# A change to a kernel

A Trainium2 kernel in raw Bass. Each change is traced through the code before it is run; then its result is given, and at the end why.

## The inputs

From the reference program:

~~~python
kernel_name = 'mk_early_fusion_d2_tok_img256_r4_02622d'
~~~

The reference program's inputs, by name, type and shape:

~~~text
x: float32 [8, 3, 64, 64]
txt: float32 [8, 77, 64]
L0_tok_ln1_g: float32 [192]
L0_tok_ln1_b: float32 [192]
L0_tok_W1: float32 [192, 64]
L0_tok_b1: float32 [64]
L0_tok_ln2_g: float32 [64]
L0_tok_ln2_b: float32 [64]
L0_tok_Wp1: float32 [64, 64]
L0_tok_bp1: float32 [64]
L0_tok_lnp_g: float32 [64]
L0_tok_lnp_b: float32 [64]
L0_tok_Wp2: float32 [64, 64]
L0_tok_bp2: float32 [64]
L0_attn_ln_g: float32 [64]
L0_attn_ln_b: float32 [64]
L0_attn_w_qkv: float32 [64, 768]
L0_attn_w_out: float32 [256, 64]
L0_attn_b_out: float32 [64]
L0_attn_res_kernel: float32 [8, 1, 33, 1]
L0_ffn_Wr: float32 [64, 8]
L0_ffn_br: float32 [8]
L0_ffn_ln_g: float32 [8, 64]
L0_ffn_ln_b: float32 [8, 64]
L0_ffn_W1: float32 [8, 64, 256]
L0_ffn_b1: float32 [8, 256]
L0_ffn_W2: float32 [8, 256, 64]
L0_ffn_b2: float32 [8, 64]
L1_attn_e: float32 [4, 512, 64]
L1_attn_p: float32 [512, 64]
L1_attn_ln_scale: float32 [64]
L1_attn_W_q: float32 [8, 64, 64]
L1_attn_W_k: float32 [8, 64, 64]
L1_attn_W_v: float32 [8, 64, 64]
L1_attn_W_o: float32 [64, 512]
L1_attn_gamma: float32 [1, 8, 1, 1]
L1_ffn_sW1: float32 [64, 64]
L1_ffn_sb1: float32 [64]
L1_ffn_sW2: float32 [64, 128]
L1_ffn_sb2: float32 [128]
L1_ffn_sW3: float32 [128, 64]
L1_ffn_sb3: float32 [64]
L1_ffn_eW1: float32 [4, 64, 128]
L1_ffn_eb1: float32 [4, 128]
L1_ffn_eW2: float32 [4, 128, 64]
L1_ffn_eb2: float32 [4, 64]
L1_ffn_eW3: float32 [4, 64, 64]
L1_ffn_eb3: float32 [4, 64]
L1_ffn_gW: float32 [64, 4]
L1_ffn_gb: float32 [4]
~~~

## The kernel

This version passes the check below. Parts that the changes do not touch are left out, as marked.

~~~python
import itertools
from contextlib import ExitStack
import numpy as np
import concourse.bass as bass
from concourse import mybir
F32 = mybir.dt.float32
F32R = mybir.dt.float32r
ALU = mybir.AluOpType
ACT = mybir.ActivationFunctionType
AX = mybir.AxisListType
B = 8
D = 64
NI = 64
NX = 77
COPIES = 3
N = COPIES * NI + NX
# ... lines 17 to 20 left out
NL = LM - ZL + 1
U = NI + NX + 1
UT = U // 2
BP = B // 2
KP = 96
UL = U + KP
H = 8
DH = 32
SC = DH ** -0.5
TAPS = 33
HALO = TAPS // 2
T0W = (COPIES - 1) * NI + UT + HALO
T1C = (COPIES - 1) * NI + UT - HALO
CW = 304
# ... lines 35 to 41 stand in the diff
E0 = 8
EH = 256
E1 = 4
ROOT = float(np.sqrt(ZL))
SIG = 11.0 / 16.0
N_S = -3.5 * SIG
S_D = 27.0 / 32.0
# ... lines 49 to 88 left out
W_P1, W_P2, W_QKV, W_S1, W_S2, W_E1, W_Q, W_K, W_VT, W_OT, W_F1 = (
    0, 64, 128, 1664, 1728, 1856, 2368, 2880, 3392, 3904, 4416)
W_W = 4416 + E0 * EH
QKV = 3 * H * DH
# ... lines 93 to 97 left out
def program(nc, xpatch, txt, w1, ln1, vec, mat, wide, const, taps, out):
    with ExitStack() as ctx:
        def sb(name, shape, dt=F32):
            return ctx.enter_context(nc.sbuf_tensor(name, shape, dt))
        sems = {}
        def sem(name):
            if name not in sems:
                sems[name] = nc.alloc_semaphore(name=name)
            return sems[name]
# ... lines 107 to 110 left out
        PS = ctx.enter_context(nc.psum_tensor("PS", [128, 8, 512], F32))
        CO = sb("CO", [128, C_W])
        VE = sb("VE", [128, V_W])
        MA = sb("MA", [128, W_Q])
        MF = sb("MF", [128, E0 * EH])
        MQ = sb("MQ", [128, 2 * H * D])
        HALVES = (slice(0, D), slice(D, 128))
        WI = sb("WI", [128, X_W])
        ident = CO[:, C_ID:C_ID + 128]
        NG = sb("NG", [128, H + 2])
        FB1 = sb("FB1", [128, 2 * E0])
        WU = sb("WU", [1, 3])
        ZK = sb("ZK", [128, 512], F32R)
        CD = sb("CD", [128, D])
        WV = sb("WV", [128, H * D])
        WQ = sb("WQ", [128, H * D])
        W2 = sb("W2", [128, 2, H, D])
# ... lines 128 to 135 stand in the diff
        def fs(name, shape, dt=F32):
            return first.enter_context(nc.sbuf_tensor(name, shape, dt))
        TP = fs("TP", [128, H, T0W + N - T1C])
        HU = fs("HU", [128, BP, U])
        XL = fs("XL", [128, BP, U])
        MV = fs("MV", [D, W_F1 - W_VT])
        HX = fs("HX", [128, BP, U])
        XAP = fs("XAP", [128, BP, UL])
        def spin(n, bank=7, low=0):
            for _ in range(n):
                if low:
                    nc.tensor.matmul(PS[low:128, bank, 0:256], ZK[:, 0:128 - low].bitcast(F32), ZK[:, 0:256].bitcast(F32),
                                     start=True, stop=True)
                else:
                    nc.tensor.matmul(PS[:, bank, :], ZK[:, 0:128], ZK[:, :], start=True, stop=True)
# ... lines 151 to 154 left out
        S = ExitStack()
        def ts(name, shape, dt=F32):
            return S.enter_context(nc.sbuf_tensor(name, shape, dt))
# ... lines 158 to 183 left out
        with nc.Block() as block:
            @block.sync
            def _(sp):
# ... lines 187 to 191 left out
                sp.dma_start(MA[:, 0:W_QKV], mat[:, 0:W_QKV]).then_inc(sem("token_mats"), 16)
                sp.dma_start(HU[:, :, NI:NI + NX], txt.rearrange("f (b n) -> f b n", b=BP)).then_inc(sem("text"), 16)
                sp.dma_start(MA[:, W_QKV:W_Q], mat[:, W_QKV:W_Q]).then_inc(sem("mats"), 16)
# ... lines 195 to 208 left out
            def _(act):
# ... lines 210 to 214 left out
                def centred(k, dst, src, rows):
                    act.wait_ge(sem("w_sum"), k + 1)
                    nc.scalar.mul(MN[0:rows, k:k + 1], MN[0:rows, k:k + 1], 1.0 / D).then_inc(sem("w_mean"), 1)
                    act.wait_ge(sem("w_mean"), k + 1)
                    nc.scalar.activation(dst[:, :], src, ACT.Identity, bias=MN[0:rows, k:k + 1]).then_inc(sem("w_cent"), 1)
# ... lines 220 to 222 left out
                nc.scalar.mul(V3[:, 1:2], VE[:, V_BA:V_BA + 1], (GRP - 1.0) / GRP).then_inc(sem("third"), 1)
                centred(0, WCA, W1A[:, :], 128)
                nc.scalar.mul(WGA[:, :], WCA[:, :], G1A[:, 0:1]).then_inc(sem("w_prep"), 1)
                centred(1, WCB, W1B[:, :], D)
                nc.scalar.mul(WGB[:, :], WCB[:, :], G1B[:, 0:1]).then_inc(sem("w_prep"), 1)
# ... lines 228 to 236 left out
                nc.scalar.copy(CB[:, 0:1], PS[:, 3, 0:1]).then_inc(sem("b1"), 1)
# ... lines 238 to 244 left out
                nc.scalar.mul(PG1[:, :], PC1[:, :], VE[:, V_G2:V_G2 + 1]).then_inc(sem("p1_prep"), 1)
                act.wait_ge(sem("bp1_mm"), 1)
                nc.scalar.copy(CB[:, 1:2], PS[:, 6, 0:1]).then_inc(sem("bp1"), 1)
# ... lines 248 to 258 left out
                for c in range(2):
                    act.wait_ge(sem("a_cent"), c + 1)
                    nc.scalar.activation(AQ[:, c, :], PS[:, 1 + c, 0:2 * U], ACT.Square).then_inc(sem("a_sq"), 1)
# ... lines 262 to 274 left out
                for c in range(2):
                    s = slice(2 * c, 2 * c + 2)
                    act.wait_ge(sem("a_norm"), c + 1)
                    nc.scalar.activation(XAP[:, s, 0:U - 1],
                                         A2[:, c, :].rearrange("p (b n) -> p b n", b=2)[:, :, 0:U - 1], ACT.Identity,
                                         scale=VE[:, V_GA:V_GA + 1], bias=VE[:, V_BA:V_BA + 1])
                    act.wait_ge(sem("a_pooled"), c + 1)
                    nc.scalar.activation(XAP[:, s, one + 1:one + 90], PL[:, s, 1:90], ACT.Identity, scale=V3[:, 0:1],
                                         bias=VE[:, V_BA:V_BA + 1])
                    nc.scalar.activation(XAP[:, s, one:one + 1], PL[:, s, 0:1], ACT.Identity, scale=V3[:, 0:1],
                                         bias=V3[:, 1:2])
                act.wait_ge(sem("wides"), 16)
                nc.scalar.mul(NG[:, :], WI[:, X_GAM:X_GAM + H + 2], -1.0)
            @block.gpsimd
            def _(pool):
# ... lines 290 to 296 stand in the diff
                pool.wait_ge(sem("text"), 16)
                pool.wait_ge(sem("stream"), 1)
                nc.gpsimd.tensor_scalar(HX[:, :, :], HU[:, :, :], VE[:, V_BO:V_BO + 1], None, ALU.add)
            @block.tensor
            def _(pe):
# ... lines 302 to 304 left out
                spin(8)
# ... lines 306 to 381 left out
            def _(dve):
                v = nc.vector
                dve.wait_ge(sem("w1_in"), 80)
                v.tensor_reduce(MN[:, 0:1], W1A[:, :], AX.X, ALU.add, negate=True).then_inc(sem("w_sum"), 1)
                v.tensor_reduce(MN[0:D, 1:2], W1B[:, :], AX.X, ALU.add, negate=True).then_inc(sem("w_sum"), 1)
                dve.wait_ge(sem("p_mean"), 1)
                v.tensor_tensor(XC0[:, :], XA0[:, :], PS[:, 0, :], ALU.subtract).then_inc(sem("p_cent"), 1)
                v.tensor_tensor(XC1[:, :], XA1[:, :], PS[0:D, 0, :], ALU.subtract).then_inc(sem("p_cent"), 1)
                dve.wait_ge(sem("token_mats"), 16)
                v.tensor_reduce(MN[:, 2:3], MA[:, W_P1:W_P1 + D], AX.X, ALU.add, negate=True).then_inc(sem("w_sum"), 1)
# ... lines 392 to 409 left out
                for c in range(2):
                    dve.wait_ge(sem("a_sq"), c + 1)
                    v.tensor_copy(AC[:, c, :], PS[:, 1 + c, 0:2 * U]).then_inc(sem("a_kept"), 1)
# ... lines 413 to 419 left out
                for c in range(2):
                    dve.wait_ge(sem("a_spread"), c + 1)
                    v.tensor_tensor(A2[:, c, :], AC[:, c, :], PS[:, 5 + c, 0:2 * U], ALU.mult).then_inc(sem("a_norm"), 1)
# ... lines 423 to 427 left out
                    v.tensor_reduce(PL[:, s, 21:22], a2[:, :, NI - 2:NI], AX.X, ALU.add).then_inc(sem("a_ends"), 1)
# ... lines 429 to 445 left out
        def within(name, rows, n):
            own = flat[0:rows, places[name] - sizes[name]:places[name]]
# ... lines 448 to 468 left out
        def logits(p, weights, n, bank=LOGITS):
# ... lines 470 to 494 left out
        def high_weights(p, n, bank):
            return nc.scalar.copy(WT[0:2 * n, p, :], PS[0:2 * n, bank, 0:NP])
        def low_weights(p, n, bank):
            return nc.vector.tensor_tensor(WT[32:32 + 2 * n, p, :], PS[0:2 * n, bank, 0:NP], WT[0:2 * n, p, :], ALU.subtract)
        def router_read(dve, tag, bias, n):
# ... lines 500 to 507 left out
            nc.vector.tensor_reduce(RM[:, 0, :], L, AX.X, ALU.max).then_inc(sem(tag + "_read"), 1)
# ... lines 509 to 511 left out
        def router_dve(dve, tag, n, gates):
# ... lines 513 to 534 left out
            if gates:
# ... lines 536 to 538 left out
                v.tensor_tensor(D_, T, wide(RM[:, 2, :]), ALU.subtract).then_inc(sem(tag + "_gsub"), 1)
# ... lines 540 to 617 left out
        S = ExitStack()
        QM = ts("QM", [128, 2, UL])
        KM = ts("KM", [128, 2, UL])
        VU = ts("VU", [128, 3, 2, H * DH])
        M3 = ts("M3", [NL, 2, 4])
        E3 = ts("E3", [NL, H, U])
        Z3 = ts("Z3", [NL, 4, H])
        P3 = ts("P3", [128, 2, H, NL])
        M1 = ts("M1", [UT, 4, 4])
        E1_ = ts("E1_", [UT, H, 2, NL])
        P1 = ts("P1", [UT, 2 * H, NL])
        Z1 = ts("Z1", [UT, 3, 2 * H])
        PT = ts("PT", [128, 2, H, U])
# ... lines 631 to 637 stand in the diff
        DD = ts("DD", [NL, 2, 4, NL])
        EE = ts("EE", [NL, 2, 2 * H, NL])
        MX = ts("MX", [NL, 4, 4])
# ... lines 641 to 660 stand in the diff
            return W_QKV + b % 2 * QKV
        def bank(b, x):
            return x + 4 if b == 0 else x
        def value_bank(b):
            return 3 if b else 5
        def quad(b, rows, width):
            return PS[0:rows, bank(b, 0):bank(b, 0) + 4, 0:width]
        with nc.Block() as block:
            @block.tensor
            def _(pe):
                def project(b):
                    if b > 1:
# ... lines 673 to 691 stand in the diff
                        pe.wait_ge(sem("f_pt"), 2)
                    pe.wait_ge(sem("f_q"), upto(b, 1, 1))
                    pe.wait_ge(sem("f_k"), upto(b, 1, 1))
# ... lines 695 to 697 left out
                    for hh in range(2):
                        for r in range(4):
                            rows = slice(32 * r, 32 * r + 32)
                            last = nc.tensor.matmul(PS[0:NL, bank(b, r), hh * U:(hh + 1) * U], QM[rows, hh, U:U + NL],
                                                    KM[rows, hh, 0:U], start=True, stop=True)
# ... lines 703 to 726 left out
                def weigh(b):
                    pe.wait_ge(sem("f_p3"), upto(b, 2, 2))
                    for hh in range(2):
                        for t in range(2):
                            for r in range(4):
                                h = 4 * hh + r
                                last = nc.tensor.matmul(PS[32 * r:32 * r + 32, bank(b, 0), hh * NL:(hh + 1) * NL],
                                                        VU[:, b % 3, t, h * DH:(h + 1) * DH], P3[:, t, h, :],
                                                        start=t == 0, stop=t == 1, skip_group_check=True)
                    last.then_inc(sem("f_wt"), 1)
                def turn_weighed(b):
                    pe.wait_ge(sem("f_wx"), upto(b, 1, 1))
                    for hh in range(2):
                        last = nc.tensor.transpose(PS[0:NL, bank(b, 1), hh * 128:(hh + 1) * 128], WX[:, hh, :], ident)
                    last.then_inc(sem("f_w"), 1)
# ... lines 742 to 753 stand in the diff
                            e = 2 * g + half
                            last = nc.tensor.matmul(PS[32 * g:32 * g + 32, TAIL, half * EH:(half + 1) * EH],
                                                    VE[0:D, V_FB + e:V_FB + e + 1].broadcast_to([D, 32]),
                                                    MF[0:D, e * EH:(e + 1) * EH], start=True, stop=True, skip_group_check=True)
                    last.then_inc(sem("fb1_mm"), 1)
                def ffn_bias_turned():
                    pe.wait_ge(sem("fb1_row"), 1)
                    for k in range(4):
                        last = nc.tensor.matmul(PS[:, TAIL, 4 * k:4 * k + 4], rows[:, k * 128:(k + 1) * 128], ident[:, 0:128:32],
                                                start=True, stop=True)
                    last.then_inc(sem("fb1_col"), 1)
                def value_out():
                    for h in range(H):
                        for o in range(2):
                            last = nc.tensor.matmul(PS[o * D:(o + 1) * D, TAIL + 1, h * D:(h + 1) * D],
# ... lines 769 to 774 stand in the diff
                        pe.wait_ge(sem("fb1"), 1)
                        pe.wait_ge(sem("wvo"), 1)
# ... lines 777 to 789 stand in the diff
                            pe.wait_ge(sem("f_st"), upto(b, STEPS, 2 * it - 1 + q))
                        else:
                            pe.wait_ge(sem("f_y0"), upto(b, 2, q + 1))
# ... lines 793 to 801 stand in the diff
                        pe.wait_ge(sem("f_u"), upto(b, 1, 1))
                        pe.wait_ge(sem("f_pt"), upto(b, 2, 2))
# ... lines 804 to 808 left out
                    for c, h in heads:
                        nc.tensor.matmul(PS[c:c + 32, TAIL + hh, 0:COPIES * NI], UU[:, b % 2, h, :],
                                         PT[:, b % 2, h, 0:NI].unsqueeze(1).broadcast_to([128, COPIES, NI]),
                                         start=True, stop=False, skip_group_check=True)
# ... lines 813 to 833 left out
                def centred():
                    pe.wait_ge(sem("f_pt"), upto(B - 1, 2, 2))
# ... lines 836 to 911 left out
                def scores(p):
# ... lines 913 to 916 left out
                    for g in range(4):
                        o, hh = divmod(g, 2)
                        for r in range(4):
                            rows = slice(32 * r, 32 * r + 32)
# ... lines 921 to 923 left out
                def sums(i):
                    pe.wait_ge(sem("n_a"), i + 1)
                    for h in range(H):
                        c = i * H + h
                        last = nc.tensor.matmul(PS[KP:128, SUMS, c // DH * NL:(c // DH + 1) * NL],
# ... lines 929 to 934 stand in the diff
                scores(0)
                proj(1, 1)
# ... lines 937 to 943 left out
                spin(2, SCORES, 96)
# ... lines 945 to 953 left out
                spin(2, SCORES, 96)
# ... lines 955 to 960 left out
                weigh(0)
                sums(7)
# ... lines 963 to 969 stand in the diff
                attend(B - 1, 0)
                attend(B - 1, 1)
                pe.wait_ge(sem("d_step"), 1)
                spin(2, NORMS)
                out_proj(B - 1)
                spin(4, NORMS)
# ... lines 976 to 978 left out
                pe.wait_ge(sem("d_squared"), BP)
                variances(BP - 1, 1, KT * (BP - 1)).then_inc(sem("d_var"), 1)
# ... lines 981 to 986 stand in the diff
                                  ).then_inc(sem("f_q"), 1)
                def exps3(b, first=0, end=H):
                    act.wait_ge(sem("f_m3"), upto(b, 1, 1))
                    for h in range(first, end):
                        r, hh = h % 4, h // 4
                        last = nc.scalar.activation(E3[:, h, :], PS[0:NL, bank(b, r), hh * U:(hh + 1) * U], ACT.Exp,
# ... lines 993 to 995 left out
                def exps1(b, k):
# ... lines 997 to 1001 left out
                    for r in (2 * k, 2 * k + 1):
                        for hh in range(2):
                            for t in range(2):
                                h, c = 4 * hh + r, (2 * hh + t) * NL
                                last = nc.scalar.activation(E1_[:, h, t, :], PS[0:UT, r, c:c + NL], ACT.Exp,
# ... lines 1007 to 1009 left out
                def turned3(b):
                    for t in range(2):
                        act.wait_ge(sem("f_t3"), upto(b, 2, t + 1))
                        src = PS[0:UT, bank(b, 2 * t):bank(b, 2 * t) + 2, 0:4 * NL]
                        dst = P3[0:UT, t, :, :].rearrange("p (k g) n -> p k (g n)", k=2)
                        nc.scalar.mul(dst, src, CO[0:UT, C_KW + t:C_KW + t + 1]).then_inc(sem("f_p3"), 1)
# ... lines 1016 to 1023 stand in the diff
                        act.wait_ge(sem("f_out"), upto(b - 1, 1, 1))
                    nc.scalar.copy(OC[:, :, :], PS[:, TAIL:TAIL + 2, 0:N]).then_inc(sem("f_oo"), 1)
                def weighed(b):
                    act.wait_ge(sem("f_wt"), upto(b, 1, 1))
                    nc.scalar.copy(WX[:, :, :], PS[:, bank(b, 0), 0:2 * NL].rearrange("p (k n) -> p k n", k=2)
# ... lines 1029 to 1033 left out
                def prepared(e):
                    if e == 0:
                        act.wait_ge(sem("fb1_mm"), 1)
                    if e == 10:
                        act.wait_ge(sem("wvo_mm"), 1)
                        nc.scalar.copy(WV[:, :], PS[:, TAIL + 1, :]).then_inc(sem("wvo"), 1)
                    elif e < E0:
                        own = slice(e * EH, (e + 1) * EH)
                        nc.scalar.mul(MF[:, own], MF[:, own], VE[:, V_FG + e:V_FG + e + 1])
                    elif e == 8:
                        nc.scalar.copy(SEL[:, :], CO[:, C_SEL:C_SEL + E0 * D])
                    else:
                        nc.scalar.mul(CD[:, :], CO[:, C_DROP:C_DROP + D], VE[:, V_LS:V_LS + 1]).then_inc(sem("cd"), 1)
                def opened(b):
                    if b > 1:
# ... lines 1049 to 1063 stand in the diff
                            else:
# ... lines 1065 to 1071 stand in the diff
                        if b == 0 and it == 0:
                            exps1(0, 1)
                        for k in (2 * it, 2 * it + 1):
                            for piece in PREPARED.get(k, ()) if b == 0 else ():
                                prepared(piece)
                            if b and k == 4:
# ... lines 1078 to 1083 stand in the diff
                            if b == B - 1:
                                for work in NORM.get(k, ()):
                                    work()
# ... lines 1087 to 1103 left out
                def weights_kept(k):
# ... lines 1105 to 1107 left out
                    else:
                        dst = (WR_[:, :, :, :].rearrange("p w h d -> p (w h d)"), W2[:, 0, :, :].rearrange("p h d -> p (h d)"),
# ... lines 1110 to 1115 left out
                def copied(p, part):
# ... lines 1117 to 1120 left out
                    dst = QL[:, p % 3, 2 * part:2 * part + 2, :, :]
                    if part:
                        nc.scalar.copy(dst, src).then_inc(sem("n_qk"), 1)
                    else:
                        nc.scalar.mul(dst, src, SC).then_inc(sem("n_qk"), 1)
# ... lines 1126 to 1158 left out
                act.wait_ge(sem("n_pad"), PADS)
# ... lines 1160 to 1162 left out
                act.wait_ge(sem("n_rck"), 1)
# ... lines 1164 to 1172 left out
            def _(pool):
                def normal1(b):
                    pool.wait_ge(sem("f_z1"), upto(b, 2, 2))
                    pool.wait_ge(sem("f_e10"), upto(b, 1, 1))
                    if b:
                        pool.wait_ge(sem("f_t1"), upto(b - 1, 2, 2))
# ... lines 1179 to 1194 stand in the diff
                    p, own = i // 2, slice(i % 2 * H, (i % 2 + 1) * H)
                    pool.wait_ge(sem("n_zr"), p + 1)
                    pool.wait_ge(sem("n_e0"), p + 1)
                    nc.gpsimd.tensor_tensor(AA[0:NL, i, :, 0:NL], EE[:, p % 2, own, :],
                                            ZR[:, p % 2, own].unsqueeze(2).broadcast_to([NL, H, NL]),
# ... lines 1200 to 1202 left out
                nc.gpsimd.memset(VU[D:128, :, :, :], 0.0).then_inc(sem("n_pad"), 1)
                pool.wait_ge(sem("n_pad"), 1)
                nc.gpsimd.memset(SL[:, :], 0.0).then_inc(sem("n_slide"), 1)
# ... lines 1206 to 1212 stand in the diff
                    pool.wait_ge(sem("n_pad"), k + 2)
                for i in range(B):
# ... lines 1215 to 1218 left out
            def _(dve):
                v = nc.vector
                def key(b):
                    dve.wait_ge(sem("f_pk"), upto(b, 1, 1))
                    v.tensor_copy(KM[:, :, :], PS[:, bank(b, 2), 0:2 * UL].rearrange("p (j n) -> p j n", j=2)
                                  ).then_inc(sem("f_k"), 1)
                def value(b):
                    dve.wait_ge(sem("f_v"), upto(b, 1, 1))
# ... lines 1227 to 1235 left out
                def top1(b):
                    dve.wait_ge(sem("f_s1"), upto(b, 1, 1))
                    for k in range(2):
                        own = slice(2 * k, 2 * k + 2)
                        v.tensor_reduce(M1[:, own, :], PS[0:UT, own, 0:4 * NL].rearrange("p r (g n) -> p r g n", g=4), AX.X,
                                        ALU.max, negate=True).then_inc(sem("f_m1x"), 1)
                def total3(b):
                    dve.wait_ge(sem("f_e3"), upto(b, 1, 1))
                    v.tensor_reduce(Z3[:, 0, :], E3[:, :, 0:NI], AX.X, ALU.add).then_inc(sem("f_z3"), 1)
# ... lines 1245 to 1266 left out
                def small(b):
                    dve.wait_ge(sem("f_w"), upto(b, 1, 1))
                    dve.wait_ge(sem("f_r3"), upto(b, 1, 1))
                    v.tensor_tensor(AA[0:NL, b, :, SMALL], PS[0:NL, bank(b, 1), 0:H * DH].rearrange("p (g n) -> p g n", g=H),
                                    Z3[:, 2, :].unsqueeze(2).broadcast_to([NL, H, DH]), ALU.mult).then_inc(sem("f_w0"), 1)
                def residual(b):
                    own = HX[HALVES[b % 2], b // 2, :]
# ... lines 1274 to 1306 left out
                        normalised(p, p).then_inc(sem("d_done"), 1)
                NORM = {2: (kept_early,), 7: (inverted,), 10: (ranked_first,),
# ... lines 1309 to 1322 stand in the diff
                                        inverse1(b + 1)
# ... lines 1324 to 1331 stand in the diff
                            if b == 0 and k == 3:
                                dve.wait_ge(sem("fb1_mm"), 1)
                                v.tensor_copy(rows, PS[:, TAIL, :]).then_inc(sem("fb1_row"), 1)
                            if b == 0 and k == 5:
                                dve.wait_ge(sem("fb1_col"), 1)
                                v.tensor_tensor(FB1[:, :].rearrange("p (g k) -> p g k", k=4),
                                                PS[:, TAIL, 0:2 * E0].rearrange("p (k g) -> p g k", g=4),
# ... lines 1339 to 1352 left out
                def shifted(i):
                    dve.wait_ge(sem("n_score"), i + 1)
                    v.tensor_reduce(MX[:, :, :], score, AX.X, ALU.max, negate=True).then_inc(sem("n_max"), 1)
# ... lines 1356 to 1392 left out
                sums = PS[KP:128, SUMS, 0:B * H // DH * NL].rearrange("p (g n) -> p g n", n=NL)
                dve.wait_ge(sem("n_sums"), B)
                v.tensor_reduce(CX[:, 0:1], sums[:, :, 1:NL], AX.XY, ALU.max).then_inc(sem("n_top"), 1)
                v.tensor_reduce(CX[:, 1:2], sums[:, :, 0], AX.X, ALU.max).then_inc(sem("n_top"), 1)
                dve.wait_ge(sem("n_top"), 2)
                v.scalar_tensor_tensor(out=CX[:, 2:3], in0=CX[:, 1:2], scalar=1.0 / ROOT, in1=CX[:, 0:1],
                                       op0=ALU.mult, op1=ALU.max).then_inc(sem("n_top"), 1)
                dve.wait_ge(sem("n_top"), 3)
# ... lines 1401 to 1407 stand in the diff
                v.tensor_scalar(RCK[:, :], RC[:, :], SIG, None, ALU.mult).then_inc(sem("n_rck"), 1)
                for b in range(B):
# ... lines 1410 to 1415 left out
        WT = sb("WT", [128, BP, NP], F32R)
        WG = sb("WG", [128, BP, NP])
# ... lines 1418 to 1422 left out
        S = ExitStack()
        PAIRS = E0 // 2
        STEPS, LAG, HOLD = BP * PAIRS, 2, 4
# ... lines 1426 to 1464 left out
        with nc.Block() as block:
            @block.tensor
            def _(pe):
# ... lines 1468 to 1569 left out
                def scores(b, m):
# ... lines 1571 to 1574 left out
                    for t in range(2 if m < LAST else 1):
# ... lines 1576 to 1581 left out
                        else:
                            for j in range(2):
                                for r, c in diagonal:
                                    last = nc.tensor.matmul(PS[HALVES[c], 1 + r, 0:NP], ZT[HALVES[r], b, 32 - 32 * j:96 - 32 * j],
                                                            PR[HALVES[r], b % 2, 2 * c + j, :], start=j == 0, stop=j == 1,
                                                            skip_group_check=True)
                        last.then_inc(sem("d_s"), 1)
                def weigh(b, m):
# ... lines 1590 to 1594 left out
                    for k in range(2 if m < LAST else 1):
                        need(pe, ("d_e", 10 * b + 2 * m + (k + 1 if m < LAST else 2)))
                        h = (m + 4 * k) * D
                        for r, t in diagonal:
                            last = nc.tensor.matmul(PS[HALVES[t], ACC[r], 0:NP],
                                                    VM[HALVES[r], b % 2, t, h:h + D] if m < LAST else VR[HALVES[r], b % 2, t, :],
                                                    EX[HALVES[r], n, k, t, :], start=m == k == 0, stop=m == LAST,
                                                    skip_group_check=True)
# ... lines 1603 to 1692 left out
            def _(act):
# ... lines 1694 to 1717 left out
                def values(n):
                    need(act, ("d_v", n + 1), ("d_pv", UNITS * (n - 1)))
                    nc.scalar.copy(VM[:, n % 2, :, :], PS[:, MADE:MADE + 2, :]).then_inc(sem("d_vm"), 1)
# ... lines 1721 to 1755 left out
                for s in range(STEPS):
# ... lines 1757 to 1768 left out
                    if s == LAG - 1:
                        for p in range(BP):
                            need(act, ("r_turned", p + 1), ("clear", 2))
                            nc.scalar.copy(WG[0:E0, p, :], PS[0:E0, 4 + p, 0:NP]).then_inc(sem("r_high"), 1)
# ... lines 1773 to 1789 left out
                own, other = HALVES[(B - 1) % 2], HALVES[B % 2]
                nc.scalar.copy(RU[own, :], RS[other, :]).then_inc(sem("d_turn"), 1)
            @block.vector
            def _(dve):
# ... lines 1794 to 1911 left out
                v.tensor_tensor(mine, RS[HALVES[o], :], mine, ALU.add).then_inc(sem("d_own"), 1)
                need(dve, ("d_own", B), ("d_turn", B))
                v.tensor_tensor(mine, RU[HALVES[o], :], mine, ALU.add).then_inc(sem("d_res"), 1)
            @block.gpsimd
            def _(pool):
# ... lines 1917 to 1925 left out
                def residual(b):
                    i, o = divmod(b, 2)
                    mine, own, other = HT[HALVES[o], i, 0:N], HALVES[o], HALVES[1 - o]
                    need(pool, ("d_acc", b + 1))
                    nc.gpsimd.tensor_tensor(mine, RS[own, :], mine, ALU.add).then_inc(sem("d_own"), 1)
                    pool.wait_ge(sem("d_own"), b + 1)
                    nc.gpsimd.tensor_copy(RU[own, :], RS[other, :]).then_inc(sem("d_turn"), 1)
                    pool.wait_ge(sem("d_turn"), b + 1)
                    nc.gpsimd.tensor_tensor(mine, RU[own, :], mine, ALU.add).then_inc(sem("d_res"), 1)
# ... lines 1935 to 1963 left out
        S = ExitStack()
# ... lines 1965 to 1983 left out
        for use in ORDER:
# ... lines 1985 to 1992 left out
        with nc.Block() as block:
# ... lines 1994 to 2127 left out
            def _(act):
# ... lines 2129 to 2142 left out
                def gate(p, q):
# ... lines 2144 to 2147 left out
                    nc.scalar.copy(GB[:, p % 2, q, :, :], PS[:, bank:bank + 2, 0:NP]).then_inc(sem("g_act"), 1)
# ... lines 2149 to 2184 left out
                for k in range(2):
                    need(act, filled("turn", k))
                    for m in range(2):
                        high_weights(2 * k + m, E1, banks("turn", k) + m).then_inc(sem("k_high"), 1)
# ... lines 2189 to 2302 left out
~~~

## The check

Each version is built for the chip and then run in the instruction-level simulator with its race detector on. The run must end, and the outputs must be finite and agree with the reference within bounds. A version can fail by a data race, a semaphore race, a deadlock, NaN or inf, wrong values, a read of memory that it has not written, or a refusal by the build. The simulator fills memory that was never written with NaN and refuses most reads of bytes that still belong to an earlier tile.

## Change 1, to the kernel above

~~~diff
--- before.py
+++ after.py
@@ -35,7 +35,9 @@
 NP = 270
 TT = 90
 NT = 3
-SW = NL + DH
+NW = 96
+SW = NW + DH
+TURNS = [[(j, (j + m) % 4) for j in range(4)] for m in range(4)]
 ITERS = 6
 EPS = 1e-5
 PF = 192
@@ -128,8 +130,10 @@
         WR_ = sb("WTURN", [128, 2, H // 2, D])
         MM = sb("MM", [128, H // 2 * D])
         SEL = sb("SEL", [128, E0 * D], F32R)
-        RC = sb("RC", [NL, 1])
-        RCK = sb("RCK", [NL, 1])
+        WQH = sb("WQH", [128, QKV], F32R)
+        WQL = sb("WQL", [128, QKV], F32R)
+        RC = sb("RC", [128, 1])
+        RCK = sb("RCK", [128, 1])
         HT = sb("HT", [128, B // 2, NP])
         AA = sb("AA", [128, B, H, SW])
         first = ExitStack()
@@ -290,7 +294,7 @@
                 nc.gpsimd.memset(ZK[:, :].bitcast(F32), 0.0).then_inc(sem("idle_tile"), 1)
                 pool.wait_ge(sem("idle_tile"), 1)
                 for k, pad in enumerate((HU[:, :, U - 1:U], XAP[:, :, U - 1:U + 1], XAP[:, :, U + NL:UL], HT[:, :, N:NP],
-                                         AA[D:128, :, :, :])):
+                                         AA[:, :, :, :])):
                     nc.gpsimd.memset(pad, 0.0).then_inc(sem("zeroed"), 1)
                     pool.wait_ge(sem("zeroed"), k + 1)
                 pool.wait_ge(sem("w1_in"), 80)
@@ -631,7 +635,7 @@
         ST = ts("ST", [128, 2, H, SW])
         NN = ts("NN", [128, H, SW])
         STD = ts("STD", [128, 3 * 8 * KP])
-        SA, TD = (STD[0:NL, k * H * SW:(k + 1) * H * SW].rearrange("p (h n) -> p h n", h=H) for k in range(2))
+        SA, TD = (STD[:, k * H * SW:(k + 1) * H * SW].rearrange("p (h n) -> p h n", h=H) for k in range(2))
         UU = ts("UU", [128, 2, H, DH])
         OC = ts("OC", [128, 2, N])
         QL = STD[:, :].rearrange("p (s j b n) -> p s j b n", s=3, j=4, b=2)
@@ -641,20 +645,21 @@
         ZZ = ts("ZZ", [NL, 2, 3, 2 * H])
         ZR = ts("ZR", [NL, 2, 2 * H])
         CX = ts("CX", [DH, 3])
-        CT = ts("CT", [NL, 1])
+        CT = ts("CT", [128, 1])
         CG = ts("CG", [DH, DH])
-        ON = ts("ON", [DH, NL])
+        ON = ts("ON", [DH, 128])
         SL = ts("SL", [NL, 2 * DH - 1])
         WX = ts("WX", [128, 2, NL])
+        XS = ts("XS", [128, UL], F32R)
         SCORES, PROJ, PINV, TAIL = 0, (4, 7), 4, 6
         rows = HU[:, :, :].rearrange("p b n -> p (b n)")[:, 0:2 * EH]
         SUMS, TOPS = 3, 4
         NORMS = 3
-        PADS = 6
+        PADS = 2
         STEPS = 2 * ITERS
         heads4 = lambda x: x.rearrange("p (g n) -> p g n", g=4)
         by_row = lambda x: x.rearrange("p (k r) n -> p r k n", k=2)
-        SMALL = slice(NL, SW)
+        SMALL = slice(NW, SW)
         def upto(b, n, k):
             return b * n + k
         def qkv(b):
@@ -673,19 +678,30 @@
                         pe.wait_ge(sem("f_pt"), upto(b - 1, 2, 2))
                     elif b:
                         pe.wait_ge(sem("f_e1"), 2)
+                    if b > 1:
+                        pe.wait_ge(sem("f_xl"), b - 1)
                     for j in range(4):
-                        last = nc.tensor.matmul(PS[:, bank(b, 1 + j // 2), (j % 2) * UL:(j % 2 + 1) * UL],
-                                                MA[:, qkv(b) + j * 128:qkv(b) + (j + 1) * 128], XAP[:, b // 2, :],
-                                                start=True, stop=True)
+                        dst = PS[:, bank(b, 1 + j // 2), (j % 2) * UL:(j % 2 + 1) * UL]
+                        if b > 1:
+                            nc.tensor.matmul(dst, WQH[:, j * 128:(j + 1) * 128], XS[:, :], start=True, stop=False)
+                            last = nc.tensor.matmul(dst, WQL[:, j * 128:(j + 1) * 128], XS[:, :], start=False, stop=True)
+                        else:
+                            last = nc.tensor.matmul(dst, MA[:, qkv(b) + j * 128:qkv(b) + (j + 1) * 128], XAP[:, b // 2, :],
+                                                    start=True, stop=True)
                         if j % 2:
                             last.then_inc(sem("f_pk" if j == 3 else "f_pq"), 1)
                 def values(b):
                     if b == 0:
                         pe.wait_ge(sem("f_q"), 1)
                     for t in range(2):
-                        last = nc.tensor.matmul(PS[0:UT, value_bank(b), t * 256:(t + 1) * 256],
-                                                XAP[:, b // 2, t * UT:(t + 1) * UT],
-                                                MA[:, qkv(b) + 512:qkv(b) + 768], start=True, stop=True)
+                        dst = PS[0:UT, value_bank(b), t * 256:(t + 1) * 256]
+                        if b > 1:
+                            x = XS[:, t * UT:(t + 1) * UT]
+                            nc.tensor.matmul(dst, x, WQH[:, 512:768], start=True, stop=False)
+                            last = nc.tensor.matmul(dst, x, WQL[:, 512:768], start=False, stop=True)
+                        else:
+                            last = nc.tensor.matmul(dst, XAP[:, b // 2, t * UT:(t + 1) * UT],
+                                                    MA[:, qkv(b) + 512:qkv(b) + 768], start=True, stop=True)
                     last.then_inc(sem("f_v"), 1)
                 def scores3(b):
                     if b == 1:
@@ -742,12 +758,17 @@
                 def turn1(b):
                     pe.wait_ge(sem("f_p1"), upto(b, 1, 1))
                     pe.wait_ge(sem("f_w0"), upto(b, 1, 1))
-                    for h in range(H):
+                    for q in range(2):
                         for t in range(2):
-                            c = h % 2 * U + t * UT
-                            last = nc.tensor.transpose(PS[0:NL, h // 2, c:c + UT], P1[:, 2 * h + t, :], ident[0:UT, 0:UT])
-                        if h % 4 == 3:
-                            last.then_inc(sem("f_t1"), 1)
+                            for m in range(3):
+                                w = min(32, NL - 32 * m)
+                                for k, g in TURNS[m]:
+                                    h = 4 * q + k
+                                    c = h % 2 * U + t * UT
+                                    last = nc.tensor.matmul(PS[32 * g:32 * g + w, h // 2, c:c + UT],
+                                                            P1[:, 2 * h + t, 32 * m:32 * m + w], ident[0:UT, 0:UT],
+                                                            start=True, stop=True, skip_group_check=True)
+                        last.then_inc(sem("f_t1"), 1)
                 def ffn_bias():
                     for half in range(2):
                         for g in range(4):
@@ -769,6 +790,11 @@
                                                     MV[:, M_VT + h * D:M_VT + (h + 1) * D],
                                                     MV[:, M_OT + h * D:M_OT + (h + 1) * D], start=True, stop=True)
                     last.then_inc(sem("wvo_mm"), 1)
+                def blanks(bank):
+                    for k, g in TURNS[3]:
+                        nc.tensor.matmul(PS[32 * g:32 * g + 32, bank, k * SW:(k + 1) * SW], ZK[:, 0:32].bitcast(F32),
+                                         ZK[:, 0:SW].bitcast(F32),
+                                         start=True, stop=True)
                 def start(b):
                     pe.wait_ge(sem("f_w0"), upto(b, 1, 1))
                     if b == 1:
@@ -777,13 +803,20 @@
                     if b > 1:
                         pe.wait_ge(sem("f_res"), upto(b - 2, 3, 3))
                     for q in range(2):
-                        for h in range(4 * q, 4 * q + 4):
-                            last = nc.tensor.matmul(PS[0:NL, TAIL + q, h % 4 * SW:(h % 4 + 1) * SW],
-                                                    AA[:, b, h, 0:NL], AA[:, b, h, :], start=True, stop=True)
+                        blanks(TAIL + q)
+                        for m in range(3):
+                            for k, g in TURNS[m]:
+                                last = nc.tensor.matmul(PS[32 * g:32 * g + 32, TAIL + q, k * SW:(k + 1) * SW],
+                                                        AA[:, b, 4 * q + k, 32 * m:32 * m + 32], AA[:, b, 4 * q + k, :],
+                                                        start=True, stop=True)
                         last.then_inc(sem("f_m0"), 1)
+                    if b == 0:
+                        pe.wait_ge(sem("n_rck"), 1)
+                        blanks(PINV)
+                        blanks(PINV + 1)
                 def step(b, it, n):
                     for q in range(2):
-                        c0 = NL if n and it == ITERS - 1 else 0
+                        c0 = NW if n and it == ITERS - 1 else 0
                         if n:
                             pe.wait_ge(sem("f_n"), upto(b, STEPS, 2 * it + q + 1))
                         elif it:
@@ -793,9 +826,11 @@
                             if b:
                                 pe.wait_ge(sem("f_st"), upto(b - 1, STEPS, STEPS - 1 + q))
                         x = NN if n else ST[:, b % 2, :, :]
-                        for h in range(4 * q, 4 * q + 4):
-                            last = nc.tensor.matmul(PS[0:NL, PINV + q, h % 4 * SW + c0:(h % 4 + 1) * SW],
-                                                    x[:, h, 0:NL], x[:, h, c0:SW], start=True, stop=True)
+                        for m in range(3):
+                            for k, g in TURNS[m]:
+                                h = 4 * q + k
+                                last = nc.tensor.matmul(PS[32 * g:32 * g + 32, PINV + q, k * SW + c0:(k + 1) * SW],
+                                                        x[:, h, 32 * m:32 * m + 32], x[:, h, c0:SW], start=True, stop=True)
                         last.then_inc(sem("f_m2" if n else "f_m1"), 1)
                 def attend(b, hh):
                     if hh == 0:
@@ -929,6 +964,8 @@
                                                 SL[:, DH - 1 - c % DH:2 * DH - 1 - c % DH], AA[0:NL, i, h, 0:NL],
                                                 start=c == 0, stop=c == B * H - 1, skip_group_check=True)
                     last.then_inc(sem("n_sums"), 1)
+                for k in range(4):
+                    spin(1, k)
                 proj(0, 0)
                 proj(0, 1)
                 proj(1, 0)
@@ -963,7 +1000,7 @@
                 turn_weighed(0)
                 pe.wait_ge(sem("n_diag"), 1)
                 pe.wait_ge(sem("n_ones"), 1)
-                nc.tensor.matmul(PS[0:NL, TOPS, 0:DH], ON[:, :], CG[:, :], start=True, stop=True).then_inc(sem("n_tops"), 1)
+                nc.tensor.matmul(PS[:, TOPS, 0:DH], ON[:, :], CG[:, :], start=True, stop=True).then_inc(sem("n_tops"), 1)
                 start(0)
                 for b in range(B):
                     body(b)
@@ -981,6 +1018,10 @@
                 spin(6, NORMS)
             @block.scalar
             def _(act):
+                def high(b):
+                    if b > 2:
+                        act.wait_ge(sem("f_v"), upto(b - 1, 1, 1))
+                    nc.scalar.copy(XS[HALVES[b % 2], :], XAP[HALVES[b % 2], b // 2, :]).then_inc(sem("f_xh"), 1)
                 def query(b):
                     act.wait_ge(sem("f_pq"), upto(b, 1, 1))
                     nc.scalar.mul(QM[:, :, :], PS[:, bank(b, 1), 0:2 * UL].rearrange("p (j n) -> p j n", j=2), SC
@@ -1016,8 +1057,8 @@
                 def turned1(b):
                     for s in range(2):
                         act.wait_ge(sem("f_t1"), upto(b, 2, s + 1))
-                        nc.scalar.copy(PT[0:NL, b % 2, 4 * s:4 * s + 4, :].rearrange("p (k g) n -> p k (g n)", k=2),
-                                       PS[0:NL, 2 * s:2 * s + 2, 0:2 * U]).then_inc(sem("f_pt"), 1)
+                        nc.scalar.copy(PT[:, b % 2, 4 * s:4 * s + 4, :].rearrange("p (k g) n -> p k (g n)", k=2),
+                                       PS[:, 2 * s:2 * s + 2, 0:2 * U]).then_inc(sem("f_pt"), 1)
                 def attended(b):
                     act.wait_ge(sem("f_o"), upto(b, 2, 2))
                     if b:
@@ -1049,15 +1090,15 @@
                         act.wait_ge(sem("f_u"), upto(b - 2, 1, 1))
                     for q in range(2):
                         act.wait_ge(sem("f_m0"), upto(b, 2, q + 1))
-                        both = heads4(PS[0:NL, TAIL + q, 0:4 * SW])
-                        nc.scalar.mul(ST[0:NL, b % 2, 4 * q:4 * q + 4, 0:NL], both[:, :, 0:NL], RCK[:, 0:1])
-                        nc.scalar.copy(ST[0:NL, b % 2, 4 * q:4 * q + 4, SMALL], both[:, :, SMALL]).then_inc(sem("f_y0"), 1)
+                        both = heads4(PS[:, TAIL + q, 0:4 * SW])
+                        nc.scalar.mul(ST[:, b % 2, 4 * q:4 * q + 4, 0:NW], both[:, :, 0:NW], RCK[:, 0:1])
+                        nc.scalar.copy(ST[:, b % 2, 4 * q:4 * q + 4, SMALL], both[:, :, SMALL]).then_inc(sem("f_y0"), 1)
                 def closed(b):
                     act.wait_ge(sem("f_st"), upto(b, STEPS, STEPS))
-                    nc.scalar.mul(UU[0:NL, b % 2, :, :], ST[0:NL, b % 2, :, SMALL], RC[:, 0:1]).then_inc(sem("f_u"), 1)
+                    nc.scalar.mul(UU[:, b % 2, :, :], ST[:, b % 2, :, SMALL], RC[:, 0:1]).then_inc(sem("f_u"), 1)
                 def body(b):
                     for it in range(ITERS):
-                        c0 = NL if it == ITERS - 1 else 0
+                        c0 = NW if it == ITERS - 1 else 0
                         for q in range(2):
                             if it:
                                 act.wait_ge(sem("f_st"), upto(b, STEPS, 2 * it - 1 + q))
@@ -1065,7 +1106,7 @@
                                 act.wait_ge(sem("f_y0"), upto(b, 2, q + 1))
                                 if b:
                                     act.wait_ge(sem("f_td"), upto(b - 1, STEPS, STEPS - 1 + q))
-                            nc.scalar.mul(SA[:, 4 * q:4 * q + 4, c0:SW], ST[0:NL, b % 2, 4 * q:4 * q + 4, c0:SW], S_D
+                            nc.scalar.mul(SA[:, 4 * q:4 * q + 4, c0:SW], ST[:, b % 2, 4 * q:4 * q + 4, c0:SW], S_D
                                           ).then_inc(sem("f_sa"), 1)
                         if b and it == 0:
                             closed(b - 1)
@@ -1078,6 +1119,8 @@
                                 attended(b - 1)
                             if b == 0 and k == 3:
                                 turned1(0)
+                            if k == 5 and b + 2 < B:
+                                high(b + 2)
                             front = FRONT if b else FIRST
                             if b + 1 < B and k in front:
                                 front[k](b + 1)
@@ -1179,16 +1222,37 @@
                     nc.gpsimd.tensor_tensor(P1[:, :, :], E1_[:, :, :, :].rearrange("p h t n -> p (h t) n"),
                                             Z1[:, 2, :].unsqueeze(2).broadcast_to([UT, 2 * H, NL]),
                                             ALU.mult).then_inc(sem("f_p1"), 1)
+                def own_weights(o):
+                    return MA[HALVES[o], W_QKV + o * QKV:W_QKV + (o + 1) * QKV]
+                def high_weights(o):
+                    nc.gpsimd.tensor_copy(WQH[HALVES[o], :], own_weights(o)).then_inc(sem("f_wh"), 1)
+                    pool.wait_ge(sem("f_wh"), o + 1)
+                def low_weights(o):
+                    nc.gpsimd.tensor_tensor(WQL[HALVES[o], :], own_weights(o), WQH[HALVES[o], :], ALU.subtract).then_inc(sem("f_wl"), 1)
+                    pool.wait_ge(sem("f_wl"), o + 1)
+                def low(b):
+                    own, other = HALVES[b % 2], HALVES[1 - b % 2]
+                    pool.wait_ge(sem("f_xh"), b - 1)
+                    nc.gpsimd.tensor_tensor(XS[other, :], XAP[own, b // 2, :], XS[own, :], ALU.subtract).then_inc(sem("f_xl"), 1)
+                    pool.wait_ge(sem("f_xl"), b - 1)
                 def body(b):
                     for it in range(ITERS):
-                        c0 = NL if it == ITERS - 1 else 0
+                        c0 = NW if it == ITERS - 1 else 0
                         for q in range(2):
                             pool.wait_ge(sem("f_sa"), upto(b, STEPS, 2 * it + q + 1))
                             pool.wait_ge(sem("f_n"), upto(b, STEPS, 2 * it + q + 1))
                             nc.gpsimd.tensor_tensor(TD[:, 4 * q:4 * q + 4, c0:SW], SA[:, 4 * q:4 * q + 4, c0:SW],
-                                                    NN[0:NL, 4 * q:4 * q + 4, c0:SW], ALU.subtract).then_inc(sem("f_td"), 1)
+                                                    NN[:, 4 * q:4 * q + 4, c0:SW], ALU.subtract).then_inc(sem("f_td"), 1)
                         if b == 0 and it == 0:
                             normal1(0)
+                        if it in (1, 2, 3, 5) and b + 2 < B:
+                            pool.wait_ge(sem("f_td"), upto(b, STEPS, 2 * it + 2))
+                        if b == 0 and it in (1, 2):
+                            high_weights(it - 1)
+                        if b == 0 and it in (3, 5):
+                            low_weights(it // 4)
+                        if b + 2 < B and it == (5 if b == 0 else 3):
+                            low(b + 2)
                         if b + 1 < B and it == 4:
                             normal1(b + 1)
                 def normalised(i):
@@ -1206,7 +1270,7 @@
                 pool.wait_ge(sem("n_slide"), 1)
                 nc.gpsimd.tensor_copy(SL[:, DH - 1:DH], CO[0:NL, C_DV:C_DV + 1]).then_inc(sem("n_slide"), 1)
                 nc.gpsimd.memset(ON[:, :], 1.0).then_inc(sem("n_ones"), 1)
-                pads = [P3[D:128, :, :, :], ST[D:128, :, :, :], NN[D:128, :, :], PT[D:128, :, :, :], UU[D:128, :, :, :]]
+                pads = [P3[D:128, :, :, :]]
                 pool.wait_ge(sem("n_slide"), 2)
                 for k, pad in enumerate(pads):
                     nc.gpsimd.memset(pad, 0.0).then_inc(sem("n_pad"), 1)
@@ -1309,14 +1373,14 @@
                         11: (rescaled, lambda: ranked(dve, "d", EARLY, NORMS, 1))}
                 def body(b):
                     for it in range(ITERS):
-                        c0 = NL if it == ITERS - 1 else 0
+                        c0 = NW if it == ITERS - 1 else 0
                         for n in range(2):
                             for q in range(2):
                                 own = slice(4 * q, 4 * q + 4)
                                 if n == 0:
                                     dve.wait_ge(sem("f_m1"), upto(b, STEPS, 2 * it + q + 1))
-                                    v.scalar_tensor_tensor(out=NN[0:NL, own, :], in0=ST[0:NL, b % 2, own, :], scalar=N_S,
-                                                           in1=heads4(PS[0:NL, PINV + q, 0:4 * SW]),
+                                    v.scalar_tensor_tensor(out=NN[:, own, :], in0=ST[:, b % 2, own, :], scalar=N_S,
+                                                           in1=heads4(PS[:, PINV + q, 0:4 * SW]),
                                                            op0=ALU.mult, op1=ALU.add).then_inc(sem("f_n"), 1)
                                     if b and b + 1 < B and it == 4 and q == 0:
                                         total1(b + 1)
@@ -1324,8 +1388,8 @@
                                 else:
                                     dve.wait_ge(sem("f_m2"), upto(b, STEPS, 2 * it + q + 1))
                                     dve.wait_ge(sem("f_td"), upto(b, STEPS, 2 * it + q + 1))
-                                    v.scalar_tensor_tensor(out=ST[0:NL, b % 2, own, c0:SW],
-                                                           in0=heads4(PS[0:NL, PINV + q, 0:4 * SW])[:, :, c0:SW],
+                                    v.scalar_tensor_tensor(out=ST[:, b % 2, own, c0:SW],
+                                                           in0=heads4(PS[:, PINV + q, 0:4 * SW])[:, :, c0:SW],
                                                            scalar=S_M, in1=TD[:, own, c0:SW],
                                                            op0=ALU.mult, op1=ALU.add).then_inc(sem("f_st"), 1)
                             k = 2 * it + n
@@ -1401,7 +1465,7 @@
                 v.tensor_scalar(CG[:, :], ident[0:DH, 0:DH], CX[:, 2:3], None, ALU.mult).then_inc(sem("n_diag"), 1)
                 small(0)
                 dve.wait_ge(sem("n_tops"), 1)
-                v.tensor_reduce(CT[:, :], PS[0:NL, TOPS, 0:DH], AX.X, ALU.max).then_inc(sem("n_top"), 1)
+                v.tensor_reduce(CT[:, :], PS[:, TOPS, 0:DH], AX.X, ALU.max).then_inc(sem("n_top"), 1)
                 dve.wait_ge(sem("n_top"), 4)
                 v.reciprocal(RC[:, :], CT[:, :]).then_inc(sem("n_rc"), 1)
                 dve.wait_ge(sem("n_rc"), 1)
~~~

### Trace

1. Hunks in order.
 - Constants: `NW = 96`, `SW = NW + DH` (128), and `TURNS`, which places row block m of head j in quadrant (j+m)%4.
 - `WQH`, `WQL` [128, 768] F32R; `RC`, `RCK` to 128 rows.
 - The `zeroed` memset covers all of `AA`; `SA`, `TD` get 128 rows of `STD`.
 - `CT`, `ON` widened; `XS` [128, 238] F32R; `PADS = 2`; `SMALL` starts at 96.
 - `project` and `values`: b > 1 uses two F32R matmuls per output, with a wait on `f_xl`.
 - `turn1` writes rotated blocks to banks 0-3; `blanks`; `start` and `step` are rotated, on banks 6, 7 and 4, 5; new wait on `n_rck`.
 - Four spins on banks 0-3; TOPS matmul to 128 rows.
 - ACT: `high`, and 128-row `turned1`, `opened`, `closed` and `SA`.
 - Pool: weight splits, `low`, `f_td` waits; four pads removed. DVE: 128-row operands.

2. Shapes. `XAP[:, s, one + 1:one + 90]` plus `one` gives 90 columns. With the zero column at U this suggests NL = 91, although the values of `LM` and `ZL` in its definition are left out. Every printed use needs only 64 < NL ≤ 96, which the pad `XAP[:, :, U + NL:UL]` with UL = U + 96 supports. 4*SW = 512 fp32 is exactly one 2 KiB bank. `TD` ends at 2*8*128 = 2048, inside `STD`'s 2304.

3. Does the rotation agree between operands? For k = 1: m=0 goes to quadrant 1, m=1 to 2, m=2 to 3, and the blank m=3 to 0. `start` contracts unrotated `AA` rows and puts output block m in quadrant g. `step` contracts `x[:, h, 32m:32m+32]` with `x[:, h, c0:SW]`; both sides carry the same row permutation, so the contraction is unchanged, and the output again lands rotated. Columns stay unrotated. The subtraction and scaling operate on identically placed `ST`, `SA`, `NN` and `TD`. `turn1` places `P1` transposed with the same `(k, g)`, so `PT` and `UU` meet row for row in `attend`.

4. Is every row of `ST` written without its memset? In bank TAIL+q each k has four quadrants: three from m = 0..2 with full M = 32, and one from `blanks(TAIL + q)`. `opened` then copies 0:96 and 96:128 for all 128 partitions. `NN` gets `out=NN[:, own, :]`, and `UU` is written whole by `closed`. The removed memsets have replacements.

5. Are padding values zero? `AA[:, :, :, :]` is zeroed in the first block. Later writes, before `start(b)` reads, are `AA[0:NL, i, :, 0:NL]` and `AA[0:NL, b, :, SMALL]`, so columns NL:96 are still zero there. Block 2 therefore yields zero rows above NL, and the blank quadrant is zero. Through N_S·0 + 0 and 0 − 0 the recurrence keeps them zero.

6. Banks 4 and 5 are blanked only at b == 0. Who used them last? TOPS = 4 is read by the `CT` reduce, followed by `n_top` 4, the reciprocal and `n_rck`; `pe.wait_ge(sem("n_rck"), 1)` orders that. Bank 5 held `turn_weighed(0)`, read by `small(0)`, and `start` opens on `f_w0`. For b ≥ 1 `bank(b, x)` is x and `value_bank` is 3, so the printed code leaves 4 and 5 to `step`. The blank quadrants survive. At the last iteration only c0 = 96 onward is rewritten and consumed.

7. Can the `n_rck` wait cycle? PE issues the TOPS matmul before `start(0)`. DVE runs `small(0)`, then waits `n_tops`, then forms RC and RCK; none of it needs a PE step after the wait. It closes.

8. `turned1` reads all 128 rows, while `turn1` writes w = 27 rows in block 2 and nothing in the m=3 quadrant. Are those bytes ever NaN? `spin(1, k)` for k = 0..3 writes whole banks 0-3 from `ZK` before `scores(0)`. Later contents are PE products, finite. These `PT` rows multiply rows of `UU` that step 5 shows to be zero, so the sum is unaffected. SUMS occupies rows 96:128 of bank 3, but its DVE reads end before RCK, well before `turn1(0)`, which needs `f_p1` from Pool's `body(0)`.

9. Bank conflicts. In `turn1` q=0 fills banks 0, 1 and increments, q=1 fills 2, 3; `turned1` reads 2s and 2s+1 after s+1. All matmuls in `turn1`, `blanks`, `start` and `step` contract from partition 0, so among them only column tiles differ, and the Trainium skill's PSUM page allows different column tiles in one bank. Each small group is start and stop together, so clearing one quadrant's bits loses no partial sum. `project(b)` waits `f_pt` before rewriting these banks.

10. Split projections. `WQH` rows 0:64 and 64:128 come from the two parity copies, `MA[HALVES[o], W_QKV + o*QKV...]`. `XS[own]` is rounded x and `XS[other]` the remainder. WQHᵀXS + WQLᵀXS = (Wh + Wl)ᵀ(xh + xl), provided both copies hold the same W, which the packing of `mat` decides and is not printed; the original contraction over 128 rows with a parity column offset fits that layout. Moving operands are 238 and 256 wide, all tiles F32R. The low terms carry the residue, so accuracy is near fp32.

11. Counts. `high(2)` makes `f_xh` 1; `low(2)` waits 1 and makes `f_xl` 1; `project(2)` waits 1. For b = 7, `high(7)` runs in body 5, giving `f_xh` 6 and `f_xl` 6, and `project(7)` waits 6. `f_wh` reaches 1, 2 at it 1, 2. `low_weights(0)` comes at it 3 and `low_weights(1)` at it 5, before `low(2)`. Each weight write precedes `f_xl` 1 on Pool with its own completion wait, so PE's wait covers `WQH` and `WQL`.

12. Reuse of `XS`. `high(3)` in body(1) waits `f_v` ≥ 3, which is `values(2)`; matmuls complete in order, so `project(2)` is finished if it precedes it. `low(3)` waits `f_xh` 2, hence the same event. `f_td` waits such as 12b + 2·it + 2 equal Pool's own increments so far.

13. Does `high(b + 2)` at k == 5 deadlock? ACT would stall until `values(b+1)`. PE can issue up to step k = 7 without `SA` of it 3, since the n = 1 step needs only `f_n`. `values` in bank 3 must be placed against `scores3`, which uses that bank too. PE's call table is left out, so its exact k cannot be fixed; no printed line makes it late.

14. Pads and operands. Pool increments `n_pad` for `VU` and for `P3`, 2 in all, equal to `PADS`. Pool never touches PSUM. In `low` both inputs start in the same half and only the output moves. The ones matmul now has M = 128, filling `CT`, `RC` and `RCK` rows.

15. Space. Growth is 6144 (`WQH`, `WQL`) + 1280 (`AA`) + 952 (`XS`) + 480 (`ST`, `NN`) plus a few bytes, near 8.9 KB per partition. `C_W`, `V_W`, `X_W` and other tiles are left out, so no total can be formed.

16. Weighing. The riskiest access is the 128-row read of banks 4 and 5, closed by `blanks(PINV)` and `blanks(PINV + 1)` behind `n_rck`; next is `XS` reuse, closed by the `f_v` wait. What remains is unseen, such as the space total, the k of `values` and the packing of `mat`. No fault appears in the printed lines, so the forecast is a pass.

Verdict before the run: it passes the check (chance of passing: 83 in 100).

### Result

The version passed the check.

## Why change 1 passed

A near version failed with a data race:

~~~text
PsumBankConflict: PSUM bank conflict (core 0): DVE READ(PS) and the earlier PE WRITE(PS) both use PSUM bank 4, partitions 0-31, and nothing orders them: the earlier instruction is PE instruction #354 and engine DVE is only synchronized with PE instructions through #352.
Prior Instruction I-684 :  PE Matmult out=[dt.float32@PS_set+2176:[[4096, 32], [1, 128]]] in=[dt.float32@ZK_set:[[512, 128], [1, 128]], dt.float32@ZK_set:[[512, 128], [1, 32]]] start_tensor_calc=True stop_tensor_calc=True tile_size=(128, 32) tile_position=(0, 0) 
[cut]
~~~

From that version to this one:

~~~diff
--- before.py
+++ after.py
@@ -803,7 +803,4 @@
                     if b > 1:
                         pe.wait_ge(sem("f_res"), upto(b - 2, 3, 3))
-                    if b == 0:
-                        blanks(PINV)
-                        blanks(PINV + 1)
                     for q in range(2):
                         blanks(TAIL + q)
@@ -814,4 +811,8 @@
                                                         start=True, stop=True)
                         last.then_inc(sem("f_m0"), 1)
+                    if b == 0:
+                        pe.wait_ge(sem("n_rck"), 1)
+                        blanks(PINV)
+                        blanks(PINV + 1)
                 def step(b, it, n):
                     for q in range(2):
~~~

The likeliest break was the new zeroing of banks 4 and 5, because bank 4 is also `TOPS` (`SUMS, TOPS = 3, 4`, `PINV` = 4). DVE still reads it in `v.tensor_reduce(CT[:, :], PS[:, TOPS, 0:DH], ...)` while PE moves on to `start(0)`. In this version PE first meets `pe.wait_ge(sem("n_rck"), 1)`. DVE raises `n_rck` only after the `CT` reduce, through `n_top` 4, the reciprocal and `n_rc`. Bank 5 is covered by `f_w0`, raised by `small(0)`, its reader.

The near version issued the blanks before the `start` matmuls, with only `f_w0` ahead of them, and `small(0)` precedes the `CT` reduce. The message names a PE write of `ZK` at offset 2176: bank 4 plus 128 columns, so k = 1, and `TURNS[3]` sends k = 1 to quadrant 0, partitions 0-31. The DVE partner is likely the `CT` reduce, which the message does not name.

The deciding rule is in the message and on the Trainium skill's PSUM page: two engines may not use one bank and quadrant at once without an order. The blanks also have to exist, since `scalar_tensor_tensor` now reads all 128 rows of `PINV`; a version without them was not run.

On a chip. No chip run of this version is shown, and a pass in the simulator leaves that open.

The trace in hindsight. The forecast was right. Step 6 decided it: it names the `CT` reduce as the last user of bank 4 and `n_rck` as the order. Its last sentence is too wide: at the last iteration only the n = 1 step is cut to column 96 onward, since `c0 = NW if n and it == ITERS - 1 else 0` leaves the n = 0 step rewriting all columns, and DVE reads them all into `NN`. Step 9 is also too wide: `project(b)` waits `f_pt` only for b > 1, and `project(1)` waits `f_e1` 2 instead.

Step 15 is slightly off: "plus a few bytes, near 8.9 KB". With NL = 91, 6144 + 1280 + 952 + 480 is 8856, and `ON` adds 37 × 4 = 148, giving 9004 bytes.

Steps 2, 8 and 15 rest on NL = 91, inferred because the values of `LM` and `ZL` in its definition are left out. Step 10 rests on the unseen packing of `mat`, and step 13 on PE's unseen call table. The pass settles the space total, the absence of a deadlock there and, for the tested inputs, the packing.

To carry over. When a change adds initialising PSUM writes to a bank that had an earlier use, find that bank's last reader on every other engine, under all its names, and check that a wait raised after that read stands before the new write.
